# A change to a kernel

A Trainium2 kernel in raw Bass. Each change is traced through the code before it is run; then its result is given, and at the end why.

## The inputs

From the reference program:

~~~python
kernel_name = 'mk_recurrent_d1_jaxref_r8_2f67fb'
~~~

The reference program's inputs, by name, type and shape:

~~~text
L0_attn_x: float32 [4, 512, 128]
L0_attn_W_dkv: float32 [128, 32]
L0_attn_W_uk: float32 [32, 512]
L0_attn_W_uv: float32 [32, 512]
L0_attn_W_dq: float32 [128, 64]
L0_attn_W_uq: float32 [64, 512]
L0_attn_W_qr: float32 [64, 256]
L0_attn_W_kr: float32 [128, 32]
L0_attn_W_out: float32 [512, 128]
L0_attn_idx_wq: float32 [128, 256]
L0_attn_idx_wk: float32 [128, 64]
L0_attn_idx_w: float32 [4]
L0_attn_raw_delta: float32 [16]
L0_ffn_wqkv: float32 [2, 128, 1536]
L0_ffn_q_scale: float32 [2, 64]
L0_ffn_k_scale: float32 [2, 64]
L0_ffn_wo: float32 [2, 512, 128]
L0_ffn_ln_g: float32 [2, 128]
L0_ffn_ln_b: float32 [2, 128]
L0_ffn_w1: float32 [2, 128, 682]
L0_ffn_b1: float32 [2, 682]
L0_ffn_w2: float32 [2, 341, 128]
L0_ffn_b2: float32 [2, 128]
~~~

## The kernel

This version passes the check below. Parts that the changes do not touch are left out, as marked.

~~~python
from contextlib import ExitStack
import numpy as np
import concourse.bass as bass
from concourse import mybir
B, L, D = 4, 512, 128
P = 128
TILES = L // P
WIN = 64
NW_T = P // WIN
CKV, CQ, ROPE, HALF = 32, 64, 32, 16
HEADS, DH = 8, 64
IDX_HEADS = 4
# ... lines 13 to 16 left out
HID = 341
HCH = [(0, 128), (128, 128), (256, HID - 256)]
PAIRS = HEADS // 2
# ... lines 20 to 26 left out
        self.at, self.n = {}, 0
    def add(self, name, width):
        self.at[name] = (self.n, self.n + width)
# ... lines 30 to 54 left out
def constants():
# ... lines 56 to 66 left out
    half = np.arange(0, DH, 2, dtype=np.float32)
# ... lines 68 to 116 left out
class Region:
    def __init__(self, full):
        self.full, self.jobs, self.read = full, {}, None
    def start(self, pe, job, read, count):
        assert job not in self.jobs, job
        self.jobs[job] = len(self.jobs) + 1
        if self.read:
            pe.wait_ge(*self.read)
        self.read = (read, count)
    def more(self, job):
        self.jobs[job] = len(self.jobs) + 1
    def nth(self, job):
        return self.jobs[job]
class Signals:
    def __init__(self, sem):
        self.x_loaded = sem("x_loaded")
        self.dve_step = sem("dve_step")
        self.var_ready = sem("var_ready")
        self.std_ready = sem("std_ready")
        self.xn_ready = sem("xn_ready")
# ... lines 137 to 146 left out
        self.zeroed = sem("zeroed")
        self.parts_ready = sem("parts_ready")
        self.ab_ready = sem("ab_ready")
        self.k_ready = sem("k_ready")
        self.v_ready = sem("v_ready")
# ... lines 152 to 218 left out
def project(nc, b, k, scope):
    F, U32 = mybir.dt.float32, mybir.dt.uint32
    ALU, ACT, AX = mybir.AluOpType, mybir.ActivationFunctionType, mybir.AxisListType
    a, C, W = k.sems, k.C, k.W
    def sb(name, shape, dt=F):
        return k.sb(name, shape, dt, scope)
# ... lines 225 to 227 left out
    stats, mv, std, rstd = sb("stats", [P, TILES, 6]), sb("mv", [P, TILES, 2]), sb("std", [P, TILES]), sb("rstd", [P, TILES])
# ... lines 229 to 236 left out
    ab, qT, kZ = sb("ab", [P, PAIRS, L]), sb("qT", [P, PAIRS, L]), sb("kZ", [P, PAIRS, 2, WIN + L])
    v = sb("v", [P, NW_T, TILES, INNER])
    S = sb("S", [P, TILES, HEADS, SLOTS])
    nmax, nbias = sb("nmax", [P, TILES, HEADS]), sb("nbias", [P, TILES, HEADS])
    rsum, rrec = sb("rsum", [P, TILES, HEADS]), sb("rrec", [P, TILES, HEADS])
    pT, oT = sb("pT", [P, 2, HEADS, P]), sb("oT", [P, PAIRS, L])
    x1, x2 = sb("x1", [P, 1 + L]), sb("x2", [P, 1 + L])
    xn = pT[:, 0, 0:TILES, :]
    spare = S[:, :, :, :].rearrange("p i h s -> p (i h s)").rearrange("p (n t) -> p n t", t=L)
    hn, hng, gl, hid = spare[:, 1, :], spare[:, 2, :], spare[:, 3:5, :], spare[:, 5:8, :]
    rX, rY, rZ = Region(a.x_full), Region(a.y_full), Region(a.z_full)
    rW, rU = Region(a.w_full), Region(a.u_full)
    rk_wide = S[:, 0:2, :, :].rearrange("p a h s -> p (a h s)").rearrange("p (c i f) -> p c i f", c=PAIRS, i=TILES)
    def pair(n):
# ... lines 251 to 256 stand in the diff
        return slice(i * P, (i + 1) * P)
    K, Q = 0, 1
    with nc.Block() as block:
        @block.tensor
        def _(pe):
            mm = nc.tensor.matmul
            rZ.start(pe, "xnT", a.xnT_ready, 1)
            pe.wait_ge(a.xn_ready, TILES)
            for i in range(TILES):
                last = nc.tensor.transpose(k.Z[:, 0, tile(i)], xn[:, i, :], C("ident"))
            last.then_inc(rZ.full, 1)
            pe.wait_ge(a.xnT_ready, 1)
            rY.start(pe, "ki", a.ki_ready, 1)
            mm(k.Y[:, 0, :], W("idxk2"), k.xnT[:, WIN:], start=True, stop=True).then_inc(rY.full, 1)
# ... lines 271 to 274 left out
            pe.wait_ge(a.zeroed, 1)
# ... lines 276 to 292 left out
            def square_sums(l, n):
                reg, r = sums(n)
                if n % PAIRS == 0:
                    r.start(pe, f"ss{l}.{n}", a.root_ready, 2 * l + 1 + n // PAIRS)
                else:
                    r.more(f"ss{l}.{n}")
                pe.wait_ge(a.sq_ready, 8 * l + n + 1)
                for i in range(TILES):
                    at = (n % PAIRS * TILES + i) * 2
# ... lines 302 to 313 stand in the diff
                    at = WIN + i * P - WIN * (1 - par)
                    last = mm(k.Z[:, par, :], hT[:, at:at + P], W("qkv", l * 3 * INNER + 2 * INNER, INNER),
                              start=True, stop=True)
                last.then_inc(rZ.full, 1)
# ... lines 318 to 326 left out
            def prob_T(l, i):
# ... lines 328 to 330 left out
                    last = nc.tensor.transpose(k.Z[:, h // 4, (h % 4) * P:(h % 4 + 1) * P], S[:, i, h, :], C("ident"))
                last.then_inc(rZ.full, 1)
            def weigh_values(l, i):
# ... lines 334 to 340 left out
                last.then_inc(rW.full, 1)
            for l in range(LAYERS):
                pe.wait_ge(a.hT_ready, 2 * l + 1)
                for n in range(8):
                    qk(l, n)
                    if n:
                        square_sums(l, n - 1)
                    if n > PAIRS:
# ... lines 349 to 363 stand in the diff
                    if i + 1 < TILES:
                        prob_T(l, i + 1)
                    weigh_values(l, i)
                rU.start(pe, f"wo{l}", a.x1_ready, l + 1)
                pe.wait_ge(a.o_ready, TILES * (l + 1))
                for c in range(PAIRS):
                    last = mm(k.Ub, W("wo", (l * PAIRS + c) * D, D), oT[:, c, :], start=(c == 0), stop=(c == PAIRS - 1))
                last.then_inc(rU.full, 1)
                rX.start(pe, f"centred{l}", a.hn_ready, l + 1)
                pe.wait_ge(a.hT_ready, 2 * l + 2)
                mm(k.X[:, 0, :], C("centre"), hT[:, WIN:], start=True, stop=True).then_inc(rX.full, 1)
                rY.start(pe, f"var{l}", a.lnh_ready, l + 1)
                pe.wait_ge(a.sqh_ready, l + 1)
                mm(k.Y[:, 0, :], C("mean_ones"), sq[:, 0, :], start=True, stop=True).then_inc(rY.full, 1)
                pe.wait_ge(a.hng_ready, l + 1)
# ... lines 379 to 385 stand in the diff
                    pe.wait_ge(a.hid_ready, 3 * l + j + 1)
                    last = mm(k.Ub, W("w2", (l * 3 + j) * D, D, rows=n), hid[0:n, j, :], start=(j == 0), stop=(j == 2))
# ... lines 388 to 394 stand in the diff
                             k.idx_h[32 * g:32 * g + 32, :, :]).then_inc(a.far_idx_stored, 16)
            sp.wait_ge(a.far_idx_stored, 16 * GR)
        @block.gpsimd
        def _(pool):
            for par in range(2):
                nc.gpsimd.memset(kiZ[half(1 - par), par, :], 0.0)
            for par in range(2):
# ... lines 402 to 407 stand in the diff
                    dst = ab[:, n, :] if n < PAIRS else qT[:, n - PAIRS, :]
                    nc.gpsimd.tensor_tensor(dst, pa[:, n % 2, :], pb[:, n % 2, :], ALU.add).then_inc(a.ab_ready, 1)
                for i in range(TILES):
                    pool.wait_ge(a.recip_ready, TILES * l + i + 1)
                    nc.gpsimd.tensor_tensor(S[:, i, :, :], S[:, i, :, :],
                                            rrec[:, i, :].unsqueeze(2).broadcast_to([P, HEADS, SLOTS]),
                                            ALU.mult).then_inc(a.prob_normed, 1)
        @block.scalar
        def _(act):
            op = nc.scalar.activation
            act.wait_ge(a.var_ready, 1)
            op(std[:, :], mv[:, :, 1], ACT.Sqrt, bias=C("eps")).then_inc(a.std_ready, 1)
            act.wait_ge(rZ.full, rZ.nth("xnT"))
            op(k.xnT[:, WIN:], k.Z[:, 0, :], ACT.Copy).then_inc(a.xnT_ready, 1)
            act.wait_ge(rY.full, rY.nth("ki"))
            act.wait_ge(a.zeroed, 1)
# ... lines 424 to 426 left out
            act.wait_ge(rX.full, rX.nth("qi"))
            op(qiT[:, :, :], k.X, ACT.Copy).then_inc(a.qi_ready, 1)
            for i in range(TILES):
                for hp in range(2):
                    reg, r = pair(hp)
                    act.wait_ge(r.full, r.nth(f"idx{i}.{hp}"))
                    op(relu[:, hp, :, far_at[i]:far_at[i + 1]], reg[:, :, 0:far_width(i)], ACT.Relu).then_inc(a.relu_ready, 1)
            def squares(l, n):
                reg, r = pair(n)
                act.wait_ge(r.full, r.nth(f"qk{l}.{n}"))
                if n >= 2:
                    r = sums(n - 2)[1]
                    act.wait_ge(r.full, r.nth(f"ss{l}.{n - 2}"))
                elif l:
                    act.wait_ge(rZ.full, rZ.nth(f"ss{l - 1}.{6 + n}"))
                    act.wait_ge(rY.full, rY.nth(f"var{l - 1}"))
                op(sq[:, n % 2, :], reg[:, 0, :], ACT.Square).then_inc(a.sq_ready, 1)
            def norms(l, which):
                reg, r = sums(PAIRS * which)
                act.wait_ge(r.full, r.nth(f"ss{l}.{PAIRS * which + PAIRS - 1}"))
# ... lines 447 to 450 left out
            def exps(l, i):
                act.wait_ge(a.nbias_ready, TILES * l + i + 1)
                for h in range(HEADS):
                    last = op(S[:, i, h, :], S[:, i, h, :], ACT.Exp, bias=nbias[:, i, h:h + 1],
                              scale=rnorm[:, Q, h // 2, i, h % 2:h % 2 + 1])
                last.then_inc(a.prob_ready, 1)
            def copy_v(l, i):
                act.wait_ge(rZ.full, rZ.nth(f"v{l}.{i}"))
                op(v[:, :, i, :], k.Z, ACT.Copy).then_inc(a.v_ready, 1)
            def copy_pT(l, i):
                act.wait_ge(rZ.full, rZ.nth(f"t{l}.{i}"))
                if i >= 2:
                    act.wait_ge(a.o_ready, TILES * l + i - 1)
                op(pT[:, i % 2, :, :], k.Z.rearrange("p a (h t) -> p (a h) t", h=4), ACT.Copy).then_inc(a.pT_ready, 1)
            for l in range(LAYERS):
                for n in range(8):
                    squares(l, n)
# ... lines 468 to 481 stand in the diff
                op(sq[:, 0, :], k.X[:, 0, :], ACT.Square).then_inc(a.sqh_ready, 1)
                act.wait_ge(rY.full, rY.nth(f"var{l}"))
                op(lnr[:, :], k.Y[:, 0, :], ACT.Ln, bias=C("eps")).then_inc(a.lnh_ready, 1)
# ... lines 485 to 487 left out
                op(hng[:, :], hn[:, :], ACT.Identity, bias=W("lnb", l, 1), scale=W("lng", l, 1)).then_inc(a.hng_ready, 1)
                for j, (off, n) in enumerate(HCH):
                    reg, r = pair(j)
                    act.wait_ge(r.full, r.nth(f"up{l}.{j}"))
                    if j >= 2:
                        act.wait_ge(a.hid_ready, 3 * l + j - 1)
                    op(gl[0:n, j % 2, :], reg[0:n, 0, :], ACT.Gelu, bias=W("b1g", 3 * l + j, 1, rows=n)).then_inc(a.gelu_ready, 1)
# ... lines 495 to 497 left out
        def _(dve):
            ve = nc.vector
            step = [0]
            def link(ins):
                step[0] += 1
                ins.then_inc(a.dve_step, 1)
                dve.wait_ge(a.dve_step, step[0])
# ... lines 505 to 519 stand in the diff
                out = score[:, i % 2, 0:n]
                dve.wait_ge(a.relu_ready, 2 * i + 2)
                link(ve.tensor_scalar(out, relu[:, 0, 0, at], W("idxw", 0, 1), None, ALU.mult))
                for h in range(1, IDX_HEADS):
                    link(ve.scalar_tensor_tensor(out, relu[:, h // 2, h % 2, at], W("idxw", h, 1), out, ALU.mult, ALU.add))
                c0 = max(n - P, 0)
                link(ve.tensor_tensor(score[:, i % 2, c0:n], score[:, i % 2, c0:n], C("far_mask")[:, P - (n - c0):], ALU.add))
# ... lines 527 to 544 left out
            def shift_tokens(src, off):
                link(ve.tensor_copy(hT[0:64, WIN:], src[0:64, off:off + L]))
                ve.tensor_copy(hT[64:128, WIN:], src[64:128, off - 1:off - 1 + L]).then_inc(a.hT_ready, 1)
            def parts(l, n):
# ... lines 549 to 551 left out
                dve.wait_ge(r.full, r.nth(f"qk{l}.{n}"))
# ... lines 553 to 557 left out
                ve.scalar_tensor_tensor(pa[:, n % 2, :], reg[:, 0, :], W("qks", 4 * l + 2 * (1 - which), 1), C(cos),
                                        ALU.mult, ALU.mult).then_inc(a.parts_ready, 1)
            def inverse_norms(l, which):
# ... lines 561 to 565 left out
                else:
                    link(ve.reciprocal(r, r))
                    ve.tensor_copy(rk_wide.rearrange("p c i (e f) -> p (c i e) f", e=2),
                                   r.rearrange("p c i e -> p (c i e)").unsqueeze(2).broadcast_to([P, PAIRS * TILES * 2, DH])
# ... lines 570 to 578 stand in the diff
                ve.tensor_tensor(S[:, i, :, :], reg.rearrange("p a (h s) -> p (a h) s", h=4),
                                 C("mask_f0" if i == 0 else "mask_f").unsqueeze(1).broadcast_to([P, HEADS, SLOTS]),
# ... lines 581 to 584 left out
                ve.tensor_tensor(nbias[:, i, :].rearrange("p (c e) -> p c e", e=2),
                                 nmax[:, i, :].rearrange("p (c e) -> p c e", e=2), rnorm[:, Q, :, i, :],
                                 ALU.mult).then_inc(a.nbias_ready, 1)
            def recips(l, i):
# ... lines 589 to 594 stand in the diff
            x, off = k.xnT, WIN
            dve.wait_ge(a.xnT_ready, 1)
            for l in range(LAYERS):
                shift_tokens(x, off)
                for n in range(8):
# ... lines 600 to 610 left out
                    if n > PAIRS:
                        norm_k(l, n - PAIRS - 1)
                norm_k(l, PAIRS - 1)
# ... lines 614 to 617 left out
                recips(l, 0)
                mask_max(l, 2)
# ... lines 620 to 625 stand in the diff
                next_best(2 * l + 1, 0)
                copy_o(l, 1)
# ... lines 628 to 631 left out
                dve.wait_ge(rU.full, rU.nth(f"wo{l}"))
                ve.tensor_tensor(x1[:, 1:], k.Ub, x[:, off:off + L], ALU.add).then_inc(a.x1_ready, 1)
# ... lines 634 to 636 left out
                keep_indices(2 * l + 1)
                dve.wait_ge(a.rstdh_ready, l + 1)
# ... lines 639 to 645 stand in the diff
                dve.wait_ge(rU.full, rU.nth(f"down{l}"))
                ve.scalar_tensor_tensor(x2[:, 1:], k.Ub, W("b2", l, 1), x1[:, 1:], ALU.add, ALU.add).then_inc(a.x2_ready, 1)
                dve.wait_ge(a.x2_ready, l + 1)
                x, off = x2, 1
def latents(nc, b, k, scope):
    F, BF = mybir.dt.float32, mybir.dt.bfloat16
    ALU, ACT = mybir.AluOpType, mybir.ActivationFunctionType
    a, C, W = k.sems, k.C, k.W
    def sb(name, shape, dt=F):
        return k.sb(name, shape, dt, scope)
# ... lines 656 to 662 left out
    rX, rY, rZ, rW = Region(a.x_full), Region(a.y_full), Region(a.z_full), Region(a.w_full)
    rU = Region(a.u_full)
    SOFT = ("kr", "qr0", "qr1")
    def tile(i):
        return slice(i * P, (i + 1) * P)
# ... lines 668 to 690 left out
    with nc.Block() as block:
        @block.tensor
        def _(pe):
            mm = nc.tensor.matmul
# ... lines 695 to 697 left out
            mm(k.X[:, 1, :], W("kr4p"), xnT, start=True, stop=True).then_inc(rX.full, 1)
            rZ.start(pe, "ckv", a.cq_ready, 1)
            mm(k.Z[0:CQ, 1, :], W("dq"), xnT, start=True, stop=True)
            mm(k.Z[:, 0, :], W("dkv4"), xnT, start=True, stop=True).then_inc(rZ.full, 1)
# ... lines 702 to 707 left out
            last.then_inc(rW.full, 1)
            pe.wait_ge(a.cq_ready, 1)
            for c in range(2):
# ... lines 711 to 713 left out
                mm(reg[:, 1, :], W("qrp", c * P, P, rows=CQ), cqT[:, :], start=True, stop=True).then_inc(r.full, 1)
            rU.start(pe, "qc0", a.qc_ready, 1)
            mm(k.Ub, k.m1[:, 0:P], cqT[:, :], start=True, stop=True).then_inc(rU.full, 1)
            rW.start(pe, "qc1", a.qc_ready, 2)
            mm(k.Wb, k.m1[:, P:2 * P], cqT[:, :], start=True, stop=True).then_inc(rW.full, 1)
# ... lines 719 to 727 left out
        def _(act):
            op = nc.scalar.activation
            def magnitude(n):
                reg, r = soft_region(n)
                act.wait_ge(r.full, r.nth(SOFT[n]))
# ... lines 733 to 739 left out
            def copy_content(c):
                bank, r = ((7, rU), (6, rW))[c]
                act.wait_ge(r.full, r.nth(f"qc{c}"))
# ... lines 743 to 753 left out
            act.wait_ge(rZ.full, rZ.nth("ckv"))
# ... lines 755 to 775 left out
        def _(pool):
            tt = nc.gpsimd.tensor_tensor
            for c in range(2):
                pool.wait_ge(a.soft_ready, c + 2)
                tt(pprod[:, 0, :], soft[:, c + 1, 0, :], C("tab_b_c"), ALU.mult).then_inc(a.pool_prod, 1)
                tt(pprod[:, 1, :], soft[:, c + 1, 1, :], C("tab_b_s"), ALU.mult).then_inc(a.pool_prod, 1)
# ... lines 782 to 788 left out
        def _(dve):
            ve = nc.vector
            step = [0]
            def link(ins):
                step[0] += 1
                ins.then_inc(a.l_step, 1)
                dve.wait_ge(a.l_step, step[0])
# ... lines 796 to 805 left out
            def take_hi(s):
# ... lines 807 to 810 left out
                ve.tensor_tensor(rest_of(s), src, dst[0], ALU.subtract).then_inc(a.rest_ready, 1)
            def lo(s):
                dve.wait_ge(a.mid_ready, s + 1)
                _, dst, _ = split_job(*order[s])
                ve.tensor_tensor(dst[2], rest_of(s), dst[1], ALU.subtract).then_inc(a.lo_ready, 1)
            ve.memset(k.key[:, :, :], 0.0).then_inc(a.keys_zeroed, 1)
            dve.wait_ge(a.keys_zeroed, 1)
            dve.wait_ge(rW.full, rW.nth("ckvs"))
            ve.tensor_copy(k.ckvS[:, :, :, :], k.Wb[:, 0:TILES * NW_T * 32].rearrange("p (i w d) -> p i w d", w=NW_T, d=32)).then_inc(a.ckvs_ready, 1)
# ... lines 820 to 837 left out
        def _(sp):
            for n, loaded in enumerate((a.idx_loaded0, a.idx_loaded1)):
                sp.dma_start(k.idxb[:, n, :].rearrange("p (r t) -> p r t", r=RB),
                             k.scratch[n * RB:(n + 1) * RB, 0:P].partition_broadcast(P)).then_inc(loaded, 16)
            for kind, name in enumerate(("content", "rope")):
                for c in range(2):
                    sp.wait_ge(a.lo_ready, order.index((name, c)) + 1)
                    sp.dma_start(k.q_scratch[kind, :, c * P:(c + 1) * P, :].rearrange("q p t -> p q t"),
                                 q3s[:, kind, c, :, :]).then_inc(a.q3_stored, 16)
            sp.wait_ge(a.q3_stored, 64)
def attend(nc, b, k, scope):
    F, BF, FH = mybir.dt.float32, mybir.dt.bfloat16, mybir.dt.float16
    ALU, ACT, AX = mybir.AluOpType, mybir.ActivationFunctionType, mybir.AxisListType
    a, C, W = k.sems, k.C, k.W
    def sb(name, shape, dt=F):
        return k.sb(name, shape, dt, scope)
    QTR = FAR // RB
    NF = TILES * QTR
    OCT = 4
# ... lines 857 to 870 left out
    rX, rY, rZ, rW = Region(a.x_full), Region(a.y_full), Region(a.z_full), Region(a.w_full)
    O2 = k.PS[:, 6:8, :]
    def tile(i):
        return slice(i * P, (i + 1) * P)
    with nc.Block() as block:
        @block.tensor
        def _(pe):
            mm = nc.tensor.matmul
            def fetch(n):
                i, q = n // QTR, n % QTR
                pe.wait_ge(a.onehot_ready, n + 1)
                rZ.start(pe, f"gc{n}", a.kc_ready, n + 1)
                for e in range(2):
                    for j in range(i + 1):
                        last = mm(k.Z[0:96, e, :], k.CX[:, j, :], onehot[:, n % 2, j, e * 512:(e + 1) * 512],
                                  start=(j == 0), stop=(j == i))
                last.then_inc(rZ.full, 1)
                rY.start(pe, f"gr{n}", a.kr_far_ready, n + 1)
                for r in range(RB):
                    for j in range(i + 1):
                        last = mm(k.Y[0:96, r // 4, (r % 4) * P:(r % 4 + 1) * P], k.XR[:, j, q * RB + r, :],
                                  onehot[:, n % 2, j, r * P:(r + 1) * P], start=(j == 0), stop=(j == i))
                last.then_inc(rY.full, 1)
# ... lines 894 to 902 left out
            def far_scores(i, o):
                reg, r = k.X, rX
                r.start(pe, f"fs{i}.{o}", a.far_ready, OCT * i + o + 1)
                if o == 0:
                    pe.wait_ge(a.kc_ready, QTR * (i + 1))
                    pe.wait_ge(a.kr_far_ready, QTR * (i + 1))
                    pe.wait_ge(a.q3_loaded, 96 * (i + 1))
                for q in range(8):
                    t, out = 8 * o + q, reg[:, q // 4, (q % 4) * P:(q % 4 + 1) * P]
                    mm(out[:, 96:P], KC[:, i % 2, t, :], k.istack[:, :], start=True, stop=True)
                    mm(out[:, 0:96], KC[:, i % 2, t, :], q3[:, 0, :, t::32], start=True, stop=False)
                    last = mm(out[:, 0:96], KR[:, i % 2, t, :], q3[:, 1, :, t::32], start=False, stop=True)
                last.then_inc(r.full, 1)
            def probs_T(i):
                rX.start(pe, f"lt{i}", a.jpT_ready, i + 1)
                pe.wait_ge(a.jnormed, i + 1)
                for h in range(HEADS):
                    last = nc.tensor.transpose(k.X[:, h // 4, (h % 4) * P:(h % 4 + 1) * P], SC[:, i % 2, h, 0:SLOTS], C("ident"))
                last.then_inc(rX.full, 1)
            def weigh(i):
                rW.start(pe, f"pv{i}", a.oT_ready, i + 1)
                pe.wait_ge(a.jpT_ready, i + 1)
                pe.wait_ge(a.blocks_ready, i + 1)
                for e in range(2):
                    for w in range(NW_T):
                        mm(O2[0:CKV, e, :].rearrange("p (t g h) -> p t g h", g=GR, h=HEADS)[:, :, 2 * w:2 * w + 2, :],
                           k.ckvS[:, i, w, :],
                           PT[:, :, :].rearrange("p h (g t) -> p t g h", g=GR)[:, 16 * e:16 * e + 16, 2 * w:2 * w + 2, :],
                           start=(w == 0), stop=False, skip_group_check=True)
                    for t in range(16 * e, 16 * e + 16):
                        last = mm(O2[0:CKV, e, (t % 16) * 32:(t % 16 + 1) * 32], V[:, i % 2, t, :],
                                  PB[:, t, :, :].rearrange("p g h -> p (g h)"), start=False, stop=True,
                                  skip_group_check=True)
                last.then_inc(rW.full, 1)
            def project_out(i):
# ... lines 938 to 940 left out
                for h in range(HEADS):
                    last = mm(k.Ub[:, 0:P], k.mo[:, h * D:(h + 1) * D], heads[:, h, :, :],
                              start=(h == 0), stop=(h == HEADS - 1))
                last.then_inc(rW.full, 1)
            def turn_back(i):
                rW.start(pe, f"fin{i}", a.out_ready, i + 1)
                pe.wait_ge(a.fT_ready, i + 1)
                nc.tensor.transpose(k.Wb[:, 0:P], fT[:, :], C("ident")).then_inc(rW.full, 1)
            for n in range(QTR):
                fetch(n)
# ... lines 951 to 975 stand in the diff
            probs_T(TILES - 1)
            weigh(TILES - 1)
# ... lines 978 to 980 left out
        def _(sp):
            loads, stores = (a.idx_loaded0, a.idx_loaded1), (a.out_stored0, a.out_stored1)
            def load_q3(i):
                if i:
                    sp.wait_ge(a.far_ready, OCT * i)
# ... lines 986 to 990 left out
            def load_idx(n):
                i, q = n // QTR, n % QTR
                if n >= 2:
                    sp.wait_ge(a.onehot_ready, n - 1)
                sp.dma_start(idxb[:, n % 2, :].rearrange("p (r t) -> p r t", r=RB),
                             k.scratch[q * RB:(q + 1) * RB, tile(i)].partition_broadcast(P)).then_inc(loads[n % 2], 16)
            def store(i):
                sp.wait_ge(a.out_ready, i + 1)
# ... lines 999 to 1004 stand in the diff
            for i in range(TILES):
# ... lines 1006 to 1010 left out
                    store(i - 1)
# ... lines 1012 to 1017 stand in the diff
            for i in range(TILES):
                pool.wait_ge(a.jrecip_ready, i + 1)
                nc.gpsimd.tensor_tensor(SC[:, i % 2, :, :], SC[:, i % 2, :, :],
                                        rrec[:, i % 2, :].unsqueeze(2).broadcast_to([P, HEADS, J]), ALU.mult).then_inc(a.jnormed, 1)
        @block.scalar
        def _(act):
            op = nc.scalar.activation
            def keep_content(n):
                i, q = n // QTR, n % QTR
                act.wait_ge(rZ.full, rZ.nth(f"gc{n}"))
                op(KC[:, i % 2, :, :].rearrange("p t (g r) -> p r g t", g=GR)[:, q * RB:(q + 1) * RB, :, :],
                   k.Z[0:96, :, :].rearrange("p a (r g t) -> p (a r) g t", g=GR, t=32), ACT.Copy).then_inc(a.kc_ready, 1)
            def keep_values(i, o):
                reg, r = k.X, rX
                act.wait_ge(r.full, r.nth(f"fs{i}.{o}"))
                if o == 0 and i >= 2:
                    act.wait_ge(rW.full, rW.nth(f"pv{i - 2}"))
                op(V[:, i % 2, 8 * o:8 * o + 8, :], reg.rearrange("p a (q c) -> p (a q) c", c=P)[:, :, 96:P],
                   ACT.Copy).then_inc(a.vfar_ready, 1)
            def exps(i):
                act.wait_ge(a.bias_ready, i + 1)
                for h in range(HEADS):
                    last = op(SC[:, i % 2, h, :], SC[:, i % 2, h, :], ACT.Exp, bias=bias[:, i % 2, h:h + 1], scale=SCALE,
                              accum_out=rsum[:, i % 2, h:h + 1])
                last.then_inc(a.jprob_ready, 1)
            def copy_PT(i):
                act.wait_ge(rX.full, rX.nth(f"lt{i}"))
                op(PT[:, :, :], k.X.rearrange("p a (h t) -> p (a h) t", h=4), ACT.Copy).then_inc(a.jpT_ready, 1)
            def copy_OT(i):
                act.wait_ge(rW.full, rW.nth(f"pv{i}"))
                op(OT[:, :, :], O2[0:CKV, :, :], ACT.Copy).then_inc(a.oT_ready, 1)
            for n in range(QTR):
# ... lines 1050 to 1062 stand in the diff
        @block.vector
        def _(dve):
# ... lines 1065 to 1067 left out
            def link(ins):
                step[0] += 1
                ins.then_inc(a.d_step, 1)
                dve.wait_ge(a.d_step, step[0])
# ... lines 1072 to 1077 left out
            def keep_rope(n):
                i, q = n // QTR, n % QTR
                dve.wait_ge(rY.full, rY.nth(f"gr{n}"))
                ve.tensor_copy(KR[:, i % 2, :, :].rearrange("p t (g r) -> p r g t", g=GR)[:, q * RB:(q + 1) * RB, :, :],
                               k.Y[0:96, :, :].rearrange("p a (r g t) -> p (a r) g t", g=GR, t=32)).then_inc(a.kr_far_ready, 1)
            def mask_local(i):
                dve.wait_ge(rX.full, rX.nth(f"ls{i}"))
# ... lines 1085 to 1087 left out
            def take_scores(i, o):
                reg, r = k.X, rX
                dve.wait_ge(r.full, r.nth(f"fs{i}.{o}"))
                dve.wait_ge(a.vfar_ready, OCT * i + o + 1)
                for g in range(GR):
                    part = reg[32 * g:32 * g + 32, :, :].rearrange("p a (q c) -> p (a q) c", c=P)[:, :, 0:96]
                    part = part.rearrange("p q (k h g) -> p q h k g", k=3, g=GR)[:, :, :, :, g]
                    last = ve.tensor_reduce(SN[32 * g:32 * g + 32, :, 8 * o:8 * o + 8].rearrange("p h t -> p t h"),
                                            part, AX.X, ALU.add)
                last.then_inc(a.far_ready, 1)
            def join_max(i):
                dve.wait_ge(a.far_ready, OCT * (i + 1))
# ... lines 1100 to 1104 left out
                ve.tensor_scalar(bias[:, i % 2, :], nmax[:, i % 2, :], SCALE, None, ALU.mult).then_inc(a.bias_ready, 1)
# ... lines 1106 to 1119 left out
            def gate_out(i):
                dve.wait_ge(rW.full, rW.nth(f"so{i}"))
                ve.tensor_tensor(fT[:, :], k.Ub[:, 0:P], k.gate[:, tile(i)], ALU.mult).then_inc(a.fT_ready, 1)
            def add_residual(i):
                dve.wait_ge(rW.full, rW.nth(f"fin{i}"))
                if i >= 2:
                    dve.wait_ge(stores[i % 2], 16 * (i // 2))
                ve.tensor_tensor(o_sb[:, i % 2, :], k.Wb[:, 0:P], k.x_in[:, i, :], ALU.add).then_inc(a.out_ready, 1)
# ... lines 1128 to 1131 left out
            keep_rope(QTR - 1)
            mask_local(0)
# ... lines 1134 to 1142 stand in the diff
                    if n < NF:
# ... lines 1144 to 1152 stand in the diff
                    add_residual(i - 1)
            recips(TILES - 1)
            spread_blocks(TILES - 1)
            gate_out(TILES - 1)
            add_residual(TILES - 1)
def build(nc, x_d, const_d, rot_d, weights_d, setup_d, scratch, q_scratch, out_d):
# ... lines 1159 to 1162 left out
    with top:
        def sb(name, shape, dt=F, ctx=top):
            return ctx.enter_context(nc.sbuf_tensor(name, shape, dt))
        def sem(name):
            return top.enter_context(nc.semaphore(name))
        consts = sb("consts", [P, cc.n])
        wts = sb("wts", [P, ww.n])
        istack = sb("istack_bf", [96, 32], BF)
        m1 = sb("m1", [CQ, HEADS * CKV])
# ... lines 1172 to 1178 stand in the diff
        def C(name, rows=P):
            return consts[0:rows, cc.at[name][0]:cc.at[name][1]]
        def W(name, lo=0, width=None, r0=0, rows=P):
            s = ww.at[name][0] + lo
            return wts[r0:r0 + rows, s:(ww.at[name][1] if width is None else s + width)]
        PS = top.enter_context(nc.psum_tensor("PS", [P, 8, 512], F))
        X, Y, Z, Wb, Ub = PS[:, 0:2, :], PS[:, 2:4, :], PS[:, 4:6, :], PS[:, 6, :], PS[:, 7, :]
        loaded, setup_pe, setup_act, setup_dve = (sem(n) for n in ("loaded", "setup_pe", "setup_act", "setup_dve"))
        with ExitStack() as scope:
            rots = sb("rots", [2 * CKV, rr.n], F, scope)
# ... lines 1189 to 1194 left out
            with nc.Block() as block:
                @block.sync
                def _(sp):
                    sp.dma_start(consts[:, :], const_d).then_inc(loaded, 16)
# ... lines 1199 to 1207 stand in the diff
                        nc.tensor.matmul(PS[0:CKV, 2 + h // 4, (h % 4) * D:(h % 4 + 1) * D],
                                         S("uvT", h * CKV, CKV), S("out", h * D, D),
# ... lines 1210 to 1216 stand in the diff
                                         scale=float(2 * np.pi)).then_inc(setup_act, 1)
                    nc.scalar.activation(sig[:, 2:3], sig[:, 0:1], ACT.Sin, scale=float(np.pi)).then_inc(setup_act, 1)
                @block.vector
                def _(dve):
                    n = [0]
                    def link(ins):
# ... lines 1223 to 1229 stand in the diff
                    link(nc.vector.tensor_tensor(sig[:, 3:4], sig[:, 2:3], sig[:, 2:3], ALU.mult))
                    link(nc.vector.tensor_scalar(sig[:, 4:5], sig[:, 3:4], -2.0, 1.0, ALU.mult, ALU.add))
                    link(nc.vector.tensor_tensor(sig[:, 5:6], sig[:, 1:2], C("sgn"), ALU.mult))
                    link(nc.vector.tensor_scalar(sig[:, 6:7], sig[:, 5:6], -1.0, None, ALU.mult))
                    cosd, sins, neg_sins = sig[:, 4:5], sig[:, 5:6], sig[:, 6:7]
                    for tab in ("tab_a", "tab_b"):
                        tc, ts = C(tab + "_c"), C(tab + "_s")
                        link(nc.vector.tensor_scalar(tmp_t[:, :], tc, sins, None, ALU.mult))
                        link(nc.vector.tensor_scalar(tc, tc, cosd, None, ALU.mult))
                        link(nc.vector.scalar_tensor_tensor(tc, ts, neg_sins, tc, ALU.mult, ALU.add))
                        link(nc.vector.scalar_tensor_tensor(ts, ts, cosd, tmp_t[:, :], ALU.mult, ALU.add))
                    link(nc.vector.tensor_scalar(rot_tab, rots[CKV:, 0:FAR * 32], sig[32:64, 4:5], None, ALU.mult))
                    link(nc.vector.scalar_tensor_tensor(rot_tab, rots[CKV:, FAR * 32:], sig[32:64, 1:2],
                                                        rot_tab, ALU.mult, ALU.add))
                    dve.wait_ge(setup_pe, HEADS)
                    link(nc.vector.tensor_copy(m1[:, :], PS[0:CQ, 0, 0:HEADS * CKV]))
                    link(nc.vector.tensor_copy(mo, PS[0:CKV, 2:4, :].rearrange("p a b -> p (a b)")))
# ... lines 1247 to 1252 stand in the diff
        def loop_sem(name):
            every.append(sem(name))
# ... lines 1255 to 1279 left out
def kernel(**inputs):
# ... lines 1281 to 1286 left out
    consts, rots = constants()
# ... lines 1288 to 1299 left out
    pieces = {
# ... lines 1301 to 1313 left out
        "delta": np.concatenate([g["raw_delta"]] * (P // HALF))[:, None],
    }
    weights = np.ascontiguousarray(np.concatenate([pieces[n] for n in ww.at], 1))
    def by_head(m, width):
        return m.reshape(m.shape[0], HEADS, width).transpose(2, 1, 0).reshape(width, -1)
    heads = {"uqT": by_head(g["W_uq"], DH), "ukT": by_head(g["W_uk"], DH), "uvT": by_head(g["W_uv"], DH),
             "out": g["W_out"].reshape(HEADS, DH, D).transpose(1, 0, 2).reshape(DH, -1)}
# ... lines 1321 to 1327 stand in the diff
    idx_scratch = nc.dram_tensor("idx_scratch", (FAR, L), mybir.dt.float16).ap()
    q_scratch = nc.dram_tensor("q_scratch", (2, 3, HEADS * 32, L), mybir.dt.bfloat16).ap()
    build(nc, *aps.values(), idx_scratch, q_scratch, out)
    r = run_bass_kernel_spmd(nc, [arrays], core_ids=[0])
    return r.results[0]["out"]
~~~

## The check

Each version is built for the chip and then run in the instruction-level simulator with its race detector on. The run must end, and the outputs must be finite and agree with the reference within bounds. A version can fail by a data race, a semaphore race, a deadlock, NaN or inf, wrong values, a read of memory that it has not written, or a refusal by the build. The simulator fills memory that was never written with NaN and refuses most reads of bytes that still belong to an earlier tile. The race detector takes semaphore waits and drains, with what follows from them, as order. Queue order serves between TensorE's matmuls and transposes, except in the row-tile case below; on another engine it does not order a compute instruction's write after an earlier compute instruction's read, whatever the distance. It also counts as data races, when nothing orders them, two engines on one PSUM bank and 32-partition quadrant, reads included; two matmuls from different row tiles of one tiling mode into one bank and quadrant; and two Pool instructions in which different Q7 cores both read or both write the same 16 partitions, the cores being counted from each operand's start partition. A wait on an engine's compute instruction covers its earlier compute instructions. Most reads of SBUF or PSUM bytes last written under another tensor's name are refused, padding included.

## Change 1, to the kernel above

~~~diff
--- before.py
+++ after.py
@@ -251,6 +251,8 @@
         return (k.X, rX) if n % 2 == 0 else (k.Y, rY)
     def sums(n):
         return (k.Ub, rU) if n < PAIRS else (k.Z[:, 0, :], rZ)
+    def spread(c):
+        return (k.Wb, rW) if c % 2 == 0 else (k.Ub, rU)
     def half(par):
         return slice(DH * par, DH * par + DH)
     def tile(i):
@@ -302,12 +304,12 @@
                     last = mm(reg[:, at:at + 2], sq[:, n % 2, tile(i)], C("pair_ones"), start=True, stop=True)
                 last.then_inc(r.full, 1)
             def spread_k(l, c):
-                rW.start(pe, f"rk{l}.{c}", a.k_ready, PAIRS * l + c + 1)
+                reg, r = spread(c)
+                r.start(pe, f"rk{l}.{c}", a.k_ready, PAIRS * l + c + 1)
                 pe.wait_ge(a.rn_ready, 2 * l + 1)
                 for i in range(TILES):
-                    last = mm(k.Wb[:, tile(i)], rk_wide[:, c, i, :], C("ident"),
-                              start=True, stop=True)
-                last.then_inc(rW.full, 1)
+                    last = mm(reg[:, tile(i)], rk_wide[:, c, i, :], C("ident"), start=True, stop=True)
+                last.then_inc(r.full, 1)
             def values(l, i):
                 rZ.start(pe, f"v{l}.{i}", a.v_ready, TILES * l + i + 1)
                 for par in range(2):
@@ -349,15 +351,15 @@
                         spread_k(l, n - PAIRS - 1)
                 square_sums(l, 7)
                 spread_k(l, PAIRS - 1)
+                values(l, 0)
                 pe.wait_ge(a.ab_ready, 8 * l + 8)
                 pe.wait_ge(a.k_ready, PAIRS * (l + 1))
                 scores(l, 0)
                 scores(l, 1)
-                values(l, 0)
+                values(l, 1)
                 scores(l, 2)
-                values(l, 1)
+                values(l, 2)
                 scores(l, 3)
-                values(l, 2)
                 values(l, 3)
                 prob_T(l, 0)
                 for i in range(TILES):
@@ -379,7 +381,9 @@
                 for j, (off, n) in enumerate(HCH):
                     reg, r = pair(j)
                     r.start(pe, f"up{l}.{j}", a.hid_ready, 3 * l + j + 1)
-                    mm(reg[0:n, 0, :], W("w1", l * 2 * HID + HID + off, n), hng[:, :], start=True, stop=True)
+                    mm(reg[0:n, 0, :], W("w1", l * 2 * HID + HID + off, n), hng[:, :],
+                       start=True, stop=True).then_inc(r.full, 1)
+                    r.more(f"up{l}.{j} linear")
                     mm(reg[0:n, 1, :], W("w1", l * 2 * HID + off, n), hng[:, :], start=True, stop=True).then_inc(r.full, 1)
                 rU.start(pe, f"down{l}", a.x2_ready, l + 1)
                 for j, (off, n) in enumerate(HCH):
@@ -388,7 +392,6 @@
                 last.then_inc(rU.full, 1)
         @block.sync
         def _(sp):
-            sp.dma_start(k.x_in[:, :, :], k.x_d[bass.ds(b, 1), :, :].rearrange("a (i p) d -> p (a i) d", p=P)).then_inc(a.x_loaded, 16)
             sp.wait_ge(a.far_idx_ready, 1)
             for g in range(GR):
                 sp.dma_start(k.scratch.rearrange("r (i g t) -> g r i t", g=GR, t=32)[g],
@@ -402,6 +405,7 @@
                 nc.gpsimd.memset(kZ[half(1 - par), :, par, :], 0.0)
                 last = nc.gpsimd.memset(kZ[half(par), :, par, 0:WIN], 0.0)
             last.then_inc(a.zeroed, 1)
+            nc.gpsimd.tensor_copy(k.x_in[:, :, :], k.x_next[:, :, :])
             for l in range(LAYERS):
                 for n in range(8):
                     pool.wait_ge(a.parts_ready, 8 * l + n + 1)
@@ -468,14 +472,11 @@
                     if n == PAIRS:
                         norms(l, K)
                 norms(l, Q)
+                copy_v(l, 0)
                 exps(l, 0)
-                copy_v(l, 0)
-                exps(l, 1)
                 copy_v(l, 1)
-                exps(l, 2)
-                copy_v(l, 2)
-                copy_v(l, 3)
-                exps(l, 3)
+                for i in range(1, TILES):
+                    exps(l, i)
                 for i in range(TILES):
                     copy_pT(l, i)
                 act.wait_ge(rX.full, rX.nth(f"centred{l}"))
@@ -505,15 +506,14 @@
             link(ve.memset(hT[:, 0:WIN], 0.0))
             link(ve.memset(x1[:, 0:1], 0.0))
             link(ve.memset(x2[:, 0:1], 0.0))
-            dve.wait_ge(a.x_loaded, 16)
             for i in range(TILES):
-                link(ve.bn_stats(stats[:, i, :], k.x_in[:, i, :]))
+                link(ve.bn_stats(stats[:, i, :], k.x_next[:, i, :]))
                 ins = ve.bn_aggr(mv[:, i, :], stats[:, i, :])
             ins.then_inc(a.var_ready, 1)
             dve.wait_ge(a.std_ready, 1)
             link(ve.reciprocal(rstd[:, :], std[:, :]))
             for i in range(TILES):
-                ve.tensor_scalar(xn[:, i, :], k.x_in[:, i, :], mv[:, i, 0:1], rstd[:, i:i + 1], ALU.subtract,
+                ve.tensor_scalar(xn[:, i, :], k.x_next[:, i, :], mv[:, i, 0:1], rstd[:, i:i + 1], ALU.subtract,
                                  ALU.mult).then_inc(a.xn_ready, 1)
             def sum_heads(i):
                 n, at = far_width(i), slice(far_at[i], far_at[i + 1])
@@ -570,9 +570,10 @@
                                    ).then_inc(a.rn_ready, 1)
             def norm_k(l, c):
                 dve.wait_ge(a.ab_ready, 8 * l + c + 1)
-                dve.wait_ge(rW.full, rW.nth(f"rk{l}.{c}"))
-                link(ve.tensor_tensor(kZ[half(0), c, 0, WIN:], ab[half(0), c, :], k.Wb[half(0), :], ALU.mult))
-                ve.tensor_tensor(kZ[half(1), c, 1, WIN:], ab[half(1), c, :], k.Wb[half(1), :], ALU.mult).then_inc(a.k_ready, 1)
+                reg, r = spread(c)
+                dve.wait_ge(r.full, r.nth(f"rk{l}.{c}"))
+                link(ve.tensor_tensor(kZ[half(0), c, 0, WIN:], ab[half(0), c, :], reg[half(0), :], ALU.mult))
+                ve.tensor_tensor(kZ[half(1), c, 1, WIN:], ab[half(1), c, :], reg[half(1), :], ALU.mult).then_inc(a.k_ready, 1)
             def mask_max(l, i):
                 reg, r = pair(i)
                 dve.wait_ge(r.full, r.nth(f"s{l}.{i}"))
@@ -589,6 +590,9 @@
                 dve.wait_ge(a.prob_ready, TILES * l + i + 1)
                 link(ve.tensor_reduce(rsum[:, i, :], S[:, i, :, :], AX.X, ALU.add))
                 ve.reciprocal(rrec[:, i, :], rsum[:, i, :]).then_inc(a.recip_ready, 1)
+            def copy_v(l, i):
+                dve.wait_ge(rZ.full, rZ.nth(f"v{l}.{i}"))
+                ve.tensor_copy(v[:, :, i, :], k.Z).then_inc(a.v_ready, 1)
             def copy_o(l, i):
                 dve.wait_ge(rW.full, rW.nth(f"o{l}.{i}"))
                 ve.tensor_copy(oT[:, :, tile(i)], k.Wb.rearrange("p (c t) -> p c t", c=PAIRS)).then_inc(a.o_ready, 1)
@@ -620,6 +624,8 @@
                 recips(l, 1)
                 mask_max(l, 3)
                 recips(l, 2)
+                copy_v(l, 2)
+                copy_v(l, 3)
                 recips(l, 3)
                 sum_heads(2 * l + 1)
                 copy_o(l, 0)
@@ -639,7 +645,7 @@
                 ve.tensor_tensor(hn[:, :], k.X[:, 0, :], rn[:, :], ALU.mult).then_inc(a.hn_ready, 1)
                 for j, (o, n) in enumerate(HCH):
                     reg, r = pair(j)
-                    dve.wait_ge(r.full, r.nth(f"up{l}.{j}"))
+                    dve.wait_ge(r.full, r.nth(f"up{l}.{j} linear"))
                     dve.wait_ge(a.gelu_ready, 3 * l + j + 1)
                     ve.scalar_tensor_tensor(hid[0:n, j, :], reg[0:n, 1, :], W("b1a", 3 * l + j, 1, rows=n),
                                             gl[0:n, j % 2, :], ALU.add, ALU.mult).then_inc(a.hid_ready, 1)
@@ -951,25 +957,16 @@
             local_scores(0)
             for i in range(TILES):
                 nxt = QTR * (i + 1)
-                far_scores(i, 0)
-                if i + 1 < TILES:
-                    fetch(nxt)
-                far_scores(i, 1)
-                if i + 1 < TILES:
-                    fetch(nxt + 1)
-                if i:
-                    probs_T(i - 1)
-                far_scores(i, 2)
-                if i + 1 < TILES:
-                    fetch(nxt + 2)
-                if i:
-                    weigh(i - 1)
-                far_scores(i, 3)
+                for o in range(OCT):
+                    if i + 1 < TILES:
+                        fetch(nxt + o)
+                    if i and o == 2:
+                        probs_T(i - 1)
+                    if i and o == 3:
+                        weigh(i - 1)
+                    far_scores(i, o)
                 if i:
                     project_out(i - 1)
-                if i + 1 < TILES:
-                    fetch(nxt + 3)
-                if i:
                     turn_back(i - 1)
                 if i + 1 < TILES:
                     local_scores(i + 1)
@@ -999,6 +996,8 @@
                 sp.dma_start(k.out_d[bass.ds(b, 1), tile(i), :].rearrange("a p d -> (a p) d"), o_sb[:, i % 2, :]).then_inc(stores[i % 2], 16)
             load_idx(2)
             load_idx(3)
+            sp.dma_start(k.x_next[:, :, :], k.x_d[bass.ds(b + 1, 1), :, :].rearrange("a (i p) d -> p (a i) d", p=P)
+                         ).then_inc(a.x_loaded, 16)
             load_q3(0)
             load_idx(4)
             load_idx(5)
@@ -1012,6 +1011,7 @@
             store(TILES - 1)
             sp.wait_ge(a.out_stored0, 16 * TILES // 2)
             sp.wait_ge(a.out_stored1, 16 * TILES // 2)
+            sp.wait_ge(a.x_loaded, 16)
         @block.gpsimd
         def _(pool):
             nc.gpsimd.memset(PB[:, :, :, :], 0.0).then_inc(a.blocks_zeroed, 1)
@@ -1050,13 +1050,13 @@
                 keep_content(n)
             for i in range(TILES):
                 for o in range(OCT):
-                    keep_values(i, o)
                     if i + 1 < TILES:
                         keep_content(QTR * (i + 1) + o)
-                    if i and o == 1:
+                    if i and o == 2:
                         copy_PT(i - 1)
-                    if i and o == 2:
+                    if i and o == 3:
                         copy_OT(i - 1)
+                    keep_values(i, o)
                 exps(i)
             copy_PT(TILES - 1)
             copy_OT(TILES - 1)
@@ -1134,9 +1134,6 @@
             one_hots(QTR)
             for i in range(TILES):
                 for o in range(OCT):
-                    take_scores(i, o)
-                    if i and o == 3:
-                        gate_out(i - 1)
                     n = QTR * (i + 1) + o
                     if n + 1 < NF:
                         one_hots(n + 1)
@@ -1144,9 +1141,12 @@
                         keep_rope(n)
                     if i and o == 0:
                         recips(i - 1)
-                    if i and o == 1:
+                    if i and o == 2:
                         spread_blocks(i - 1)
+                    take_scores(i, o)
                 join_max(i)
+                if i:
+                    gate_out(i - 1)
                 if i + 1 < TILES:
                     mask_local(i + 1)
                 if i:
@@ -1172,7 +1172,7 @@
         mo_rot = sb("mo_rot", [2 * CKV, HEADS * D])
         mo = mo_rot[0:CKV, :]
         rot_tab = mo_rot[CKV:2 * CKV, :]
-        x_in = sb("x_in", [P, TILES, D])
+        x_in, x_next = sb("x_in", [P, TILES, D]), sb("x_next", [P, TILES, D])
         xnT = sb("xnT", [P, WIN + L])
         gate = sb("gate", [P, L])
         idx_h = sb("idx_h", [P, TILES, 32], FH)
@@ -1199,9 +1199,10 @@
                     sp.dma_start(wts[:, :], weights_d).then_inc(loaded, 16)
                     sp.dma_start(setw[:, :], setup_d).then_inc(loaded, 16)
                     sp.dma_start(rots[CKV:, :], rot_d).then_inc(loaded, 16)
+                    sp.dma_start(x_next[:, :, :], x_d[0:1, :, :].rearrange("a (i p) d -> p (a i) d", p=P)).then_inc(loaded, 16)
                 @block.tensor
                 def _(pe):
-                    pe.wait_ge(loaded, 64)
+                    pe.wait_ge(loaded, 80)
                     for h in range(HEADS):
                         nc.tensor.matmul(PS[0:CQ, 0, h * CKV:(h + 1) * CKV], S("uqT", h * CQ, CQ),
                                          S("ukT", h * CKV, CKV), start=True, stop=True)
@@ -1210,7 +1211,7 @@
                                          start=True, stop=True).then_inc(setup_pe, 1)
                 @block.scalar
                 def _(act):
-                    act.wait_ge(loaded, 64)
+                    act.wait_ge(loaded, 80)
                     nc.scalar.activation(sig[:, 0:1], W("delta"), ACT.Sigmoid).then_inc(setup_act, 1)
                     act.wait_ge(setup_act, 1)
                     nc.scalar.activation(sig[:, 1:2], sig[:, 0:1], ACT.Sin, bias=C("negpi"),
@@ -1223,7 +1224,7 @@
                         n[0] += 1
                         ins.then_inc(setup_dve, 1)
                         dve.wait_ge(setup_dve, n[0])
-                    dve.wait_ge(loaded, 64)
+                    dve.wait_ge(loaded, 80)
                     link(nc.vector.memset(xnT[:, 0:WIN], 0.0))
                     link(nc.vector.tensor_copy(istack[:, :], C("istack", 96)))
                     dve.wait_ge(setup_act, 3)
@@ -1247,6 +1248,7 @@
         nc.all_engine_barrier()
         k = Core()
         k.sb, k.C, k.W, k.PS, k.X, k.Y, k.Z, k.Wb, k.Ub = sb, C, W, PS, X, Y, Z, Wb, Ub
+        k.x_next = x_next
         k.x_in, k.xnT, k.gate, k.idx_h, k.istack, k.m1, k.mo, k.rot_tab = x_in, xnT, gate, idx_h, istack, m1, mo, rot_tab
         k.x_d, k.out_d, k.scratch, k.q_scratch = x_d, out_d, scratch, q_scratch
         every = []
@@ -1321,7 +1323,7 @@
     setup = np.ascontiguousarray(np.concatenate([heads[n] for n in ss.at], 1))
     nc = bacc.Bacc("TRN2", target_bir_lowering=False, num_devices=1)
     dt = mybir.dt.float32
-    arrays = {"x_dram": np.ascontiguousarray(g["x"]), "consts_dram": consts, "rots_dram": rots,
+    arrays = {"x_dram": np.concatenate([g["x"], g["x"][:1]]), "consts_dram": consts, "rots_dram": rots,
               "weights_dram": weights, "setup_dram": setup}
     aps = {n: nc.dram_tensor(n, m.shape, dt, kind="ExternalInput").ap() for n, m in arrays.items()}
     out = nc.dram_tensor("out", (B, L, D), dt, kind="ExternalOutput").ap()
~~~

### Trace

1. The hunks, in order.
- `spread(c)`: `k.Wb`/`rW` (bank 6) for even c, `k.Ub`/`rU` (bank 7) for odd c.
- `spread_k` writes `reg` from `spread(c)`.
- PE order: `values(l, 0)` moves ahead of the `ab_ready` and `k_ready` waits.
- The `up` matmuls increment `r.full` twice; new job `"up{l}.{j} linear"`.
- The sync load of `x_in` in `project` is removed.
- Pool gains `tensor_copy(k.x_in, k.x_next)`, no wait, no increment.
- ACT keeps `copy_v` 0 and 1 only, reordered.
- DVE drops the `x_loaded` wait and reads `k.x_next`.
- `norm_k` reads `spread(c)`.
- DVE gains `copy_v` 2 and 3, incrementing `v_ready`.
- The `hid` step waits on the `linear` job.
- `attend`: PE, ACT and DVE loops reordered; sync prefetches batch b+1 into `x_next` and waits for `x_loaded` at its end.
- `build`: `x_next` allocated, first load on `loaded`, waits 64 to 80; `x_dram` gains one batch.

2. `x_next` and `x_in`. Setup issues five DMAs of 16; 80 is the full count. `nc.all_engine_barrier()` follows, so batch 0 is written before DVE and Pool read it. For b = 3 the slice `ds(4, 1)` lies inside the five batches. `sp.wait_ge(a.x_loaded, 16)` completes the prefetch inside `attend`. Is the Pool copy ordered against the prefetch, the earlier `add_residual` and the later readers of `x_in`? Later Pool increments of `ab_ready` cover it, and DVE waits on those in `norm_k`. The lines between the phases (1255 to 1279) are left out. Growth is 2 KiB per partition. GpSimd with two SBUF operands from partition 0 is legal.

3. Jobs on `rU`, layer 0: `ss0.0` to `ss0.3` (1 to 4), `rk0.1` (5), `rk0.3` (6), `wo0` (7), `down0` (8). `rk0.1` starts after the stored read `root_ready >= 1`, so ACT has read the sums. `rk0.3` waits `k_ready >= 2`; `wo0` waits `k_ready >= 4`. On `rW`: `rk0.0`, then `rk0.2` waits `k_ready >= 1`; the first `o` job then waits `k_ready >= 3`. `norm_k` increments `k_ready` on its second read of `reg`, in order c = 0..3 on DVE, so each count names the right reader. No overwrite precedes its read.

4. `values(l, 0)` on Z. `rZ.start` waits for the read stored by `ss{l}.4`: `root_ready >= 2l + 2`, raised by `norms(l, Q)`, which needs `ss{l}.7`, issued earlier on PE. It reads `hT`, covered by `hT_ready >= 2l + 1`. ACT then runs `copy_v(l, 0)`, `exps(l, 0)`, `copy_v(l, 1)`. PE runs `values 1` after `v_ready >= 1` and `values 2` after `v_ready >= 2`; `exps(l, 0)` needs only `scores(l, 0)` and DVE's `mask_max(l, 0)`. No cycle here.

5. `v_ready` from two engines. Can DVE's increment meet a wait meant for ACT's? `values(l, 2)` starts only at count 4l+2, which takes both ACT copies, and DVE's `copy_v(l, 2)` waits for its `rZ.full` value. The increments are therefore chained 1, 2 (ACT), 3, 4 (DVE). `scores(l, 3)` follows `values(l, 2)`, which needs nothing from DVE past `mask_max(l, 1)`; `values(l, 3)` waits for DVE's `copy_v(l, 2)`, which sits after `recips(l, 2)`, needing `exps(l, 2)`, free of PE. `prob_T(l, 0)` takes Z at `v_ready >= 4l+4`. The chain closes the question.

6. The split `up` job. `start` sets `up0.0` to n+1, `more` sets `linear` to n+2, matching two increments. Gelu reads `reg[0:n, 0, :]` (bank 0 or 2) while the second matmul writes `reg[0:n, 1, :]` (bank 1 or 3). The Trainium skill, "PSUM — Partial Sum Buffer", places collisions at one bank and quadrant; these banks differ. `up0.2` on X waits `hid_ready >= 1`, which follows `gelu_ready >= 1` and the `linear` wait. Both readers are done before the overwrite.

7. `attend`, i = 0 (QTR = 4 from the four fetches per tile, NF = 16). `fetch(4)` needs `onehot_ready >= 5` from `one_hots(QTR)`, `kc_ready >= 4` and `kr_far_ready >= 4`. DVE at o = 0: `one_hots(5)` reuses slot 1 of `fetch(3)`; its body is left out. Then `keep_rope(4)`, `take_scores(0, 0)`. ACT: `keep_content(4)`, `keep_values(0, 0)`. `far_scores(0, 0)` takes X after `mask_local(0)`, and `q3_loaded >= 96` comes from `load_q3(0)`, behind waits on `onehot_ready` 1 and 2 only. All three engines advance in step.

8. i = 1. `keep_content(8)` and `keep_rope(8)` write slot 0 of `KC`, `KR`, read by `far_scores(0, 0..3)`. Each waits for a job of `fetch(8)`, issued after those matmuls, and a wait covers earlier PE instructions. At o = 2: `probs_T(0)` takes X at `far_ready >= 6`, raised at DVE's o = 1, and needs `jnormed >= 1` from `recips(0)` at o = 0. `copy_PT(0)` raises `jpT_ready`; `far_scores(1, 2)` waits for it. `spread_blocks(0)` stands before `take_scores(1, 2)`; its body is left out, and neither `jpT_ready` nor `lt0` depends on that later step. At o = 3: `weigh(0)` needs `blocks_ready >= 1`, already issued; `copy_OT(0)` precedes `keep_values(1, 3)`. No wait points forward.

9. Tail of i = 1. PE: `project_out(0)`, `turn_back(0)` waits `fT_ready >= 1`. DVE: `join_max(1)`, `gate_out(0)`, `mask_local(2)`, `add_residual(0)`. `gate_out(0)` needs `so0` only; `local_scores(2)` follows `turn_back(0)` and feeds `mask_local(2)`. `weigh(1)` rewrites banks 6 and 7 after `out_ready >= 1`, which follows `gate_out(0)` on DVE. Is `V` slot 0 safe? `keep_values(2, 0)` waits `pv0`. `PT` rewritten by `copy_PT(1)` waits `lt1`, issued after `weigh(0)`.

10. `SC`, `rsum`, `rrec` slots. `mask_local(2)` writes slot 0 after `ls2`, later on PE than `probs_T(0)`. `exps(2)` follows `join_max(2)`, after `recips(0)`. Sync: `load_q3(i)` waits `far_ready >= 4i`; DVE now issues `one_hots(4i+5)` before `take_scores(i, 0)`. Does that index load sit behind `load_q3`? `load_idx(5)` follows `load_q3(0)`, which has no wait; for i ≥ 1, `far_ready >= 4i` is raised before DVE reaches trip i. Inside trip 0, `one_hots(6..8)` precede `take_scores(0, 3)`, so `load_idx(8)` must precede `load_q3(1)`. The old order issued `one_hots(7)` before `take_scores(0, 3)` but `one_hots(8)` after it. The sync loop (1006 to 1010) is left out, so the position of `load_idx(8)` is not visible.

11. Last trip, i = 3: no fetches; `probs_T(2)`, `weigh(2)`, then `probs_T(3)`, `weigh(3)` meet `recips(3)` and `spread_blocks(3)` on DVE. The counts run out evenly.

12. Weighing. No printed line gives a fault. Two points rest on unseen lines: the place of `load_idx(8)` against `load_q3(1)`, where a wrong order would be a deadlock, and the phase boundaries. The riskiest new access is the prefetch into `x_next`, closed on its completion side by `sp.wait_ge(a.x_loaded, 16)`; the shared `v_ready` is closed by the `rZ.start` chain. The forecast is a pass.

Verdict before the run: it passes the check (chance of passing: 70 in 100).

### Result

The version failed with a data race.

~~~text
RaceCondition: Serialization hazard (Pool instruction with Q7 core 0 writing SBUF partitions 64-79 then Pool instruction with Q7 core 4 writing SBUF partitions 64-79): the earlier instruction is Pool instruction #10 and engine Pool is only synchronized with Pool instructions through #4 when the current instruction issues; two Q7 cores both reading, or both writing, the same 16 SBUF partitions at the same time can corrupt data and hang the Pool engine (seen on trn2 hardware). Make the Pool engine wait for the earlier instruction's completion before it issues the current one.
Earlier instruction:
I-847 :  PL Memset out=[dt.float32@kZ_set+295488:[[4608, 64], [1152, 4], [1, 64]]] mode=Const constant=0  update:S[zeroed]++1
Current instruction:
I-848 :  PL TensorCopy out=[dt.float32@x_in_set:[[512, 128], [1, 512]]] in=[dt.float32@x_next_set:[[512, 128], [1, 512]]] 
~~~

## Trying a fix

The message names two neighbouring Pool instructions. I-847, #10, is the last `kZ[half(par), :, par, 0:WIN]` memset, with `par` 1: it covers 64 partitions and starts at 64, so Q7 core 0 writes 64-79. I-848 is the added `tensor_copy(k.x_in, k.x_next)`: it covers 128 partitions from 0, so core 4 writes 64-79. Different tensors do not matter, because the cores meet on the partitions. Pool is synchronized only through #4, and queue order is no barrier between cores. The added copy, issued with no wait, set this off. The later full-height `tensor_tensor` instructions wait for `parts_ready`, behind `zeroed` through PE and DVE. A repair must order all the memsets before the copy. `last` already raises `zeroed`, so a Pool wait for 1 directly before the copy supplies that. The printed phases add no other such pair.

~~~diff
--- before.py
+++ after.py
@@ -406,4 +406,5 @@
                 last = nc.gpsimd.memset(kZ[half(par), :, par, 0:WIN], 0.0)
             last.then_inc(a.zeroed, 1)
+            pool.wait_ge(a.zeroed, 1)
             nc.gpsimd.tensor_copy(k.x_in[:, :, :], k.x_next[:, :, :])
             for l in range(LAYERS):
~~~

The wait on `zeroed` covers instruction #10 and the Pool memsets before it, so core 4 cannot meet core 0 on partitions 64-79. The count stays 1, as the existing PE and ACT waits expect, and the memsets depend on nothing later, so no cycle appears. No space is added. The first fault may have hidden another: the left-out `sp` loop and the place of `load_idx(8)`, the batch boundaries, or the reordered `attend` loops. A pass is still more likely. Chance of passing: 77 in 100.

The patched version passed the check.

The pass confirms the missing Pool wait as the fault and bears out that the copy needs no completion wait of its own; the patched version was not run on a chip. The patch cures the fault and gives up only overlap between the memsets and the copy. The cause says that a repair "must order all the memsets"; only the three starting at partition 64 conflict, since the others share cores with the copy.

## Why change 1 failed

The rule is the check's: Pool cores count from each operand's start partition, and two unordered Pool instructions may not both write, or both read, the same 16 partitions through different cores. No byte needs to be shared.

In the kernel before the change, the memsets either share a start partition or touch disjoint halves. The next Pool instruction waited on `parts_ready`, which follows a `qk` job issued after `pe.wait_ge(a.zeroed, 1)`.

The Trainium skill, "GPSIMD Engine Reference", agrees that consecutive Pool instructions are no barrier between cores. On trn2 such a meeting has been seen to corrupt data and hang the engine, as the message says; whether the cores meet depends on timing.

The trace in hindsight. Step 2 went wrong. It tested the copy "against the prefetch, the earlier `add_residual` and the later readers of `x_in`" and closed with "GpSimd with two SBUF operands from partition 0 is legal." It looked only for accesses to the same bytes; no step visited the preceding Pool instructions. They are printed directly above the added line: memsets on `half(par)` and `half(1 - par)`, with no Pool wait on `zeroed` after them. Step 12's "No printed line gives a fault" is therefore false, and it named the prefetch as the riskiest access. The counts in step 3 and the `v_ready` chain in step 5 hold. Step 5's "free of PE" is too broad: `exps(l, 2)` waits for `mask_max(l, 2)`, which waits for PE's `s{l}.2`. PE issues that job before `values(l, 3)`, so there is still no cycle. The deadlock left open in step 10 over `load_idx(8)` is absent: the patched version keeps that order and ends.

To carry over. When a Pool instruction is added, compare its operands' start partitions with those of the Pool instructions before and after it, even on unrelated tensors. Compare outputs with outputs and inputs with inputs. Where the partitions of such a pair overlap and the starts differ, look for a wait between them, direct or through other engines, that covers the earlier instruction's completion.
